# A change to a kernel

A Trainium2 kernel in raw Bass. Each change is traced through the code before it is run; then its result is given, and at the end why.

## The inputs

From the reference program:

~~~python
kernel_name = 'mk_vit_tower_cls_d1_tok_img768_r4_ede17e'
~~~

The reference program's inputs, by name, type and shape:

~~~text
x: float32 [128, 3, 84, 84]
cls_tok: float32 [1, 1, 192]
L0_tok_w0: float32 [12, 3, 3, 3]
L0_tok_s0: float32 [12]
L0_tok_b0: float32 [12]
L0_tok_wdw: float32 [588, 1, 3, 3]
L0_tok_sdw: float32 [588]
L0_tok_bdw: float32 [588]
L0_tok_wpw: float32 [588, 12, 1, 1]
L0_tok_spw: float32 [588]
L0_tok_bpw: float32 [588]
L0_tok_w1: float32 [48, 12, 4, 4]
L0_tok_s1: float32 [48]
L0_tok_b1: float32 [48]
L0_tok_w2: float32 [48, 48, 2, 2]
L0_tok_s2: float32 [48]
L0_tok_b2: float32 [48]
L0_tok_w3: float32 [192, 48, 2, 2]
L0_tok_s3: float32 [192]
L0_tok_b3: float32 [192]
L0_attn_W_attn: float32 [192, 576]
L0_attn_b_attn: float32 [576]
L0_attn_W_proj: float32 [192, 192]
L0_attn_b_proj: float32 [192]
L0_ffn_norm1_w: float32 [192]
L0_ffn_norm1_b: float32 [192]
L0_ffn_qkv_w: float32 [576, 192]
L0_ffn_qkv_b: float32 [576]
L0_ffn_proj_w: float32 [192, 192]
L0_ffn_proj_b: float32 [192]
L0_ffn_norm2_w: float32 [192]
L0_ffn_norm2_b: float32 [192]
L0_ffn_w_gate: float32 [192, 8]
L0_ffn_W1: float32 [8, 192, 768]
L0_ffn_b1: float32 [8, 768]
L0_ffn_W2: float32 [8, 768, 192]
L0_ffn_b2: float32 [8, 192]
~~~

## The kernel

This version passes the check below. Parts that the changes do not touch are left out, as marked.

~~~python
from contextlib import ExitStack
import concourse.bass as bass
from concourse import mybir
# ... lines 4 to 9 stand in the diff
NIMG, CIN, HW = 128, 3, 84
G7, RH = 7, 12
NREG = G7 * G7
C1, C2, E = 12, 48, 192
RG = 10
NGRP = 5
BI = 16
# ... lines 17 to 19 left out
SPS = 2 * NGRP
LANES = RG * C1
WIN = RH + 2
LINE = BI * WIN
GRPR = [RG] * (NGRP - 1) + [NREG - RG * (NGRP - 1)]
CH = 2 * BI * RH
NTOK = 26
HEADS, HD = 12, 16
# ... lines 28 to 33 stand in the diff
    shape = list(a.shape)
    shape[dim] = n
# ... lines 36 to 41 stand in the diff
    return 2 * CPB * i + CPB * b + CPB - 2 + part
def vit_tower(nc, A, out):
    def all_patches(i, k, u):
        full, part = (sum(32 * GRPR[t % NGRP] for t in range(m) if t % 2 == u) for m in (SPS, k))
        return full * i + part + 1
    with ExitStack() as ctx:
        def sb(name, shape, dt=F32, to=ctx):
            return to.enter_context(nc.sbuf_tensor(name, shape, dt))
        def sem(name):
            return ctx.enter_context(nc.semaphore(name))
        ident = sb("ident", [128, 128])
# ... lines 53 to 57 left out
        sin = sb("sin", [96, NTOK])
        iota8 = sb("iota8", [128, NEXP])
# ... lines 60 to 76 stand in the diff
        w0h = sb("w0h", [90, 3, LANES], F32R, to=conv)
        w0l = sb("w0l", [90, 3, LANES], F32R, to=conv)
        wpwh = sb("wpwh", [LANES, NGRP, LANES], F32R, to=conv)
# ... lines 80 to 96 left out
        whole = ExitStack()
        w0 = sb("w0", [90, 3, LANES], to=whole)
# ... lines 99 to 115 stand in the diff
        kbd = [sb(f"kbd{u}", [96, 2, 4, 6 * NTOK], to=att) for u in range(2)]
        P = [sb(f"P{u}", [128, HEADS, NTOK], to=att) for u in range(2)]
        PT = [sb(f"PT{u}", [104, 3, 128], to=att) for u in range(2)]
        vbd = [sb(f"vbd{u}", [104, 4, E], to=att) for u in range(2)]
# ... lines 120 to 138 stand in the diff
        w_built = sem("w_built")
        xin_loaded = sem("xin_loaded")
# ... lines 141 to 160 left out
        def load(dst, src):
            loads.append((dst, src))
        for dst, name in ((ident, "k_ident"), (regmask, "k_regmask"), (headmask, "k_headmask"), (vmask, "k_vmask"),
# ... lines 164 to 171 stand in the diff
        load(s3row[:], A["L0_tok_s3"].unsqueeze(0).broadcast_to([128, E]))
        load(b3row[:], A["L0_tok_b3"].unsqueeze(0).broadcast_to([128, E]))
# ... lines 174 to 203 left out
        proj_out = sem("proj_out")
        ps_cleared = sem("ps_cleared")
# ... lines 206 to 228 stand in the diff
            for u in range(2):
                sp.sem_inc(p_loaded[u], 1)
            for dst, src in loads:
                sp.dma_start(dst, src).then_inc(w_loaded, 16)
# ... lines 233 to 239 left out
            def shift_h1(i, b):
                sp.wait_ge(h1_done, 2 * i + b + 1)
                sp.dma_start(h1[64:128, 0:(21 * 21 - 1) * BI], h1[0:64, BI:21 * 21 * BI]
                             ).then_inc(h1_shifted, 16)
            def step(i, k):
                if k % NGRP == 1 and k > NGRP:
                    shift_h1(i, k // NGRP - 1)
                if not (isinstance(i, int) and SPS * i + k + 3 >= SPS * NSB):
                    sp.wait_ge(xl_done, 3 * (SPS * i + k + 3))
                    load_xin(i, k + 3)
                sp.wait_ge(gelu3_done, 3 * (SPS * i + k + 1) + 6)
                sp.wait_ge(conv1_steps, SPS * i + k + 1)
                for r in range(GRPR[k % NGRP]):
                    for h in range(2):
                        sp.dma_start(patches[k % 2][:, h, r, :], g3[r * C1 + 6 * h:r * C1 + 6 * h + 6, :, :]
                                     ).then_inc(p_loaded[k % 2], 16)
            sp.wait_ge(cleared, 1)
            load_xin(0, 0)
            for k in range(1, 3):
                sp.wait_ge(xl_done, 3 * k)
# ... lines 260 to 267 left out
            shift_h1(NSB - 1, 1)
            sp.wait_ge(conv3_mm, 1)
# ... lines 270 to 285 stand in the diff
                last = pool.memset(t[:], 0.0)
            last.then_inc(cleared, 1)
            pool.sem_inc(dl_done, 6)
            def low_of_input(i, k):
                n = SPS * i + k
                pool.wait_ge(xh_done, n + 1)
                for j in range(3):
                    y = slice(4 * j, 4 * j + 4)
                    pool.tensor_tensor(xl[:, y], xin[:, y], xh[:, y].bitcast(F32), ALU.subtract).then_inc(xl_done, 1)
# ... lines 295 to 301 left out
            def step(i, k):
                low_of_depthwise(i, k)
                if not (isinstance(i, int) and SPS * i + k + 2 >= SPS * NSB):
                    low_of_input(i, k + 2)
# ... lines 306 to 316 left out
            pool.memset(ot1[64:65, :, :], 1.0).then_inc(ones_set, 1)
            for a in range(2):
# ... lines 319 to 329 left out
                    last.then_inc(kbd_ready, 1)
                with pool.Fori(0, NITS // 2) as i:
# ... lines 332 to 337 stand in the diff
            pe.sem_inc(conv1_steps, 2)
            pe.sem_inc(conv2_blocks, 1)
            pe.sem_inc(down_mm, 1)
            pe.sem_inc(v_mm, 2)
            def conv0(i, k, first):
                n = SPS * i + k
                for j in range(3):
                    if first == 1:
# ... lines 346 to 400 left out
            def step(i, k):
                static = isinstance(i, int)
                pointwise(i, k, static and SPS * i + k == SPS * NSB - 1)
                if not (static and SPS * i + k + 2 >= SPS * NSB):
                    conv0(i, k + 2, None)
                if k % NGRP == 1 and k > NGRP:
                    conv2(i, k // NGRP - 1)
                if not (static and SPS * i + k == 0):
                    conv1(i, k - 1)
# ... lines 410 to 439 left out
            def attention(a):
# ... lines 441 to 515 left out
                for n, (s, m) in enumerate(pairs):
                    if a or n >= 2:
                        pe.wait_ge(proj_out, len(pairs) * a + n - 1)
# ... lines 519 to 530 left out
            for s in range(NTOK):
                for h in range(2):
# ... lines 533 to 576 stand in the diff
            act.wait_ge(cleared, 1)
            act.sem_inc(gelu3_done, 6)
# ... lines 579 to 585 stand in the diff
                if not first:
                    act.wait_ge(pw_done, 3 * (n - 1) + 6)
                for j in range(3):
                    act.wait_ge(conv0_done, 3 * n + j + 1)
                    act.activation(g0[u][:, 4 * j + 1:4 * j + 5, :, 1:RH + 1].rearrange("p y i x -> p (y i) x"),
                                   ps[0:LANES, 2 * j:2 * j + 2, 0:CH], ACT.Gelu,
                                   bias=sb0[:, 1:2], scale=sb0[:, 0:1]).then_inc(gelu0_done, 1)
            def high_of_input(i, k):
# ... lines 594 to 597 left out
                act.copy(xh[:], xin[:]).then_inc(xh_done, 1)
            def gelu_dw(i, k):
                n = SPS * i + k
                act.wait_ge(dw_done, n + 1)
                def gelu_rows(j):
                    y = slice(4 * j, 4 * j + 4)
                    act.activation(acc[k % 2][:, y], acc[k % 2][:, y], ACT.Gelu,
                                   bias=sbdw[:, 1, k % NGRP:k % NGRP + 1]).then_inc(gelud_done, 1)
# ... lines 606 to 616 left out
            def gelu3(i, k):
                n = SPS * i + k
                act.wait_ge(p_loaded[1 - k % 2], all_patches(i, k, 1 - k % 2))
                for j in range(3):
                    act.wait_ge(pw_done, 3 * n + j + 1 + 6)
                    src = ps[0:LANES, 2 * j:2 * j + 2, 0:CH].rearrange("p c (l x) -> p c l x", x=RH)
                    dst = g3[:].rearrange("p (y x) (a b i) -> p a b y i x", y=4, a=3, b=3)
                    for b in range(3):
                        last = act.activation(dst[:, j, b], src[:, :, :, 4 * b:4 * b + 4], ACT.Gelu,
                                              bias=bpw[:, k % NGRP:k % NGRP + 1])
# ... lines 627 to 651 left out
            def step(i, k):
                static = isinstance(i, int)
                gelu_dw(i, k)
                more = not (static and SPS * i + k + 2 >= SPS * NSB)
                if more:
                    high_of_input(i, k + 2)
                if not (static and SPS * i + k < 2):
                    gelu1(i, k - 2)
                gelu3(i, k)
                if more:
                    gelu0(i, k + 2, False)
                if k % NGRP == 1 and k > NGRP:
                    gelu2(i, k // NGRP - 1)
# ... lines 665 to 681 left out
            def turn_tokens(a):
                for n, (h, s, m) in enumerate(quads):
# ... lines 684 to 688 left out
                    else:
                        act.activation(dst, src, ACT.Identity, scale=lnwb[:, 2 * a - 2, h:h + 1],
                                       bias=lnwb[:, 2 * a - 1, h:h + 1]).then_inc(tr_out, 1)
            def attention(a):
# ... lines 693 to 703 left out
                def gather(t, sub):
                    for h in range(2):
                        src = NT[:, h, :, bass.ds(t * BI + 4 * sub, 4)].rearrange("p s i -> p i s")
                        last = act.copy(xg[sub % 2][:, h].rearrange("p i (c s) -> p i c s", c=4), bc(src, 2, 4))
                    last.then_inc(xg_ready, 1)
                def turn(t, u, final):
                    for sub in range(4):
# ... lines 711 to 720 left out
                        at = t * BI + 4 * sub
# ... lines 722 to 724 left out
                        act.activation(ot1[0:64, :, bass.ds(at, 4)],
                                       ps[0:64, 7, 104:208].rearrange("p (j q) -> p q j", j=4),
                                       ACT.Identity).then_inc(o_out, 1)
# ... lines 728 to 734 left out
                act.activation(P[0][:], P[0][:], ACT.Exp, scale=HD ** -0.5).then_inc(s_exp, 1)
# ... lines 736 to 746 left out
            attention(1)
            std(3)
# ... lines 749 to 770 stand in the diff
            def link(ins):
                links[0] += 1
# ... lines 773 to 778 stand in the diff
            link(dve.tensor_tensor(pwrep[:], pwrep[:], spwrep[:], ALU.mult))
            for g in range(NGRP):
# ... lines 781 to 789 left out
            for h in range(2):
                src = wa[0][:, h, 0:2 * E].rearrange("p (n e) -> p n e", e=2)
# ... lines 792 to 796 left out
            dve.sem_inc(pw_done, 6)
            dve.sem_inc(qk_out, 2)
# ... lines 799 to 805 stand in the diff
                dve.wait_ge(gelu0_done, 3 * (n + 1))
                dve.wait_ge(dl_done, 3 * (n - 1) + 6)
                o = acc[u][:].rearrange("p y (i x) -> p (y i) x", x=RH)
                for t in range(9):
                    dy, dx = divmod(t, 3)
                    src = g0[u][:, dy:dy + RH, :, dx:dx + RH].rearrange("p y i x -> p (y i) x")
                    if t == 0:
                        ins = dve.tensor_scalar(o, src, wdw[:, g, 0:1], None, ALU.mult)
                    else:
                        dve.wait_ge(dwtap, 8 * n + t)
                        ins = dve.scalar_tensor_tensor(o, src, wdw[:, g, t:t + 1], o, ALU.mult, ALU.add)
# ... lines 817 to 820 left out
            for n, (s, m) in enumerate(pairs):
                dve.wait_ge(conv3_mm, n + 1)
                a = max(s, 1)
                dve.tensor_tensor(H[:, a:s + m, :], ps[:, n % 4, (a - s) * E:m * E].rearrange("p (t e) -> p t e", e=E),
                                  bc(b3row[:], 1, s + m - a), ALU.add).then_inc(h_ready, 1)
            dve.wait_ge(h_ready, len(pairs))
# ... lines 827 to 845 left out
            def attention(a):
# ... lines 847 to 905 left out
                for n, (s, m) in enumerate(pairs):
                    dve.wait_ge(proj_mm, len(pairs) * a + n + 1)
# ... lines 908 to 911 left out
                dve.wait_ge(proj_out, len(pairs) * (a + 1))
            layernorm(0, H, N)
            attention(0)
            layernorm(1, H, X)
# ... lines 916 to 921 stand in the diff
                last = dve.max(top[:, s, :], logits[:, s, :])
            link(last)
            for s in range(NTOK):
                last = dve.max_index(topi[:, s, :], top[:, s, :], logits[:, s, :])
            link(last)
            link(dve.tensor_copy(topf[:], topi[:, :, 0:2]))
# ... lines 928 to 960 stand in the diff
    reg = np.zeros((LANES, 2 * RG), f)
# ... lines 962 to 969 left out
    k["k_causal"] = np.where(np.arange(NTOK)[None, :] <= q[:, None], 0, -1e30).astype(f)
    inv = (f(1) / np.power(f(10000), np.arange(0, HD, 2, dtype=f) / f(HD))).astype(f)
# ... lines 972 to 977 stand in the diff
    a = a.reshape((NREG * C1,) + tail)
    a = np.concatenate([a, np.zeros((NGRP * LANES - NREG * C1,) + tail, a.dtype)])
# ... lines 980 to 1027 left out
def kernel(**inputs):
# ... lines 1029 to 1033 left out
    arrays, A = {}, {}
# ... lines 1035 to 1038 left out
        A[name] = nc.dram_tensor(f"in_{name}_dram", a.shape, _mybir.dt.from_np(a.dtype), kind="ExternalInput").ap()
# ... lines 1040 to 1043 left out
~~~

## The check

Each version is built for the chip and then run in the instruction-level simulator with its race detector on. The run must end, and the outputs must be finite and agree with the reference within bounds. A version can fail by a data race, a semaphore race, a deadlock, NaN or inf, wrong values, a read of memory that it has not written, or a refusal by the build. The simulator fills memory that was never written with NaN and refuses most reads of bytes that still belong to an earlier tile. The race detector takes semaphore waits and drains, with what follows from them, as order. Queue order serves between TensorE's matmuls and transposes, except in the row-tile case below; on another engine it does not order a compute instruction's write after an earlier compute instruction's read, whatever the distance. It also counts as data races, when nothing orders them, two engines on one PSUM bank and 32-partition quadrant, reads included; two matmuls from different row tiles of one tiling mode into one bank and quadrant; and two Pool instructions in which different Q7 cores both read or both write the same 16 partitions, the cores being counted from each operand's start partition. A wait on an engine's compute instruction covers its earlier compute instructions. Most reads of SBUF or PSUM bytes last written under another tensor's name are refused, padding included.

## Change 1, to the kernel above

~~~diff
--- before.py
+++ after.py
@@ -4,6 +4,8 @@
 F32 = mybir.dt.float32
 F32R = mybir.dt.float32r
 U32 = mybir.dt.uint32
+I32 = mybir.dt.int32
+BF16 = mybir.dt.bfloat16
 ACT = mybir.ActivationFunctionType
 ALU = mybir.AluOpType
 AX_X = mybir.AxisListType.X
@@ -28,6 +30,20 @@
 NEXP, HID = 8, 768
 HC = HID // 128
 EPS = 1e-5
+TOPK = 2
+SLOTS = TOPK * NIMG * NTOK
+ET = 256
+ECAP = NIMG * NTOK + ET
+TILES = (SLOTS + NEXP * (ET - 1)) // ET
+MAXT = NIMG * NTOK // ET
+R_BASE = 0
+R_STEP = R_BASE + NEXP
+R_TILE = R_STEP + MAXT
+R_TRI = R_TILE + TILES
+R_ID = R_TRI + NEXP * NEXP
+R_FILL = R_ID + NTOK
+R_ALL = R_FILL + 2
+CMB = [(0, 7), (7, 7), (14, 6), (20, 6)]
 CONSTS = ["k_ident", "k_regmask", "k_headmask", "k_vmask", "k_causal", "k_cos", "k_sin", "k_iota"]
 def bc(ap, dim, n):
     a = ap.unsqueeze(dim)
@@ -36,6 +52,21 @@
     return a.broadcast_to(shape)
 CPS = [-(-r // 3) for r in GRPR]
 CPB = sum(CPS) + 2
+def at(table, t):
+    return table[0:1, t:t + 1] if isinstance(t, int) else table[0:1, bass.ds(t, 1)]
+def run_tiles(eng, step):
+    for v in range(2):
+        step(0, v)
+    whole = (TILES - 2) // 4
+    with eng.Fori(0, whole) as i:
+        for v in range(2, 6):
+            step(i, v)
+    for v in range(4 * whole + 2, TILES + 2):
+        step(0, v)
+def inside(i, v):
+    return not isinstance(i, int) or v < TILES
+def started(i, v):
+    return not isinstance(i, int) or v >= 0
 def conv1_chunk(i, k, c):
     return 2 * CPB * i + CPB * (k // NGRP) + sum(CPS[:k % NGRP]) + c
 def conv2_chunk(i, b, part):
@@ -60,17 +91,21 @@
         sb0 = sb("sb0", [LANES, 2])
         sb1 = sb("sb1", [128, 2])
         sb2 = sb("sb2", [128, 2])
-        w3 = sb("w3", [128, 2, E])
-        s3row = sb("s3row", [128, E])
-        b3row = sb("b3row", [128, E])
-        wa = [sb(f"wa{a}", [97, 2, 3 * E]) for a in range(2)]
-        wrot = sb("wrot", [97, 2, 2 * E])
-        wp0 = [sb(f"wp0_{a}", [128, E]) for a in range(2)]
-        wp1 = [sb(f"wp1_{a}", [65, E]) for a in range(2)]
         lnwb = sb("lnwb", [96, 4, 2])
         wg = sb("wg", [96, 2, NEXP])
-        b2 = sb("b2", [NEXP, E])
         b1t = sb("b1t", [128, NEXP * HC])
+        route = sb("route", [128, R_ALL])
+        upper = sb("upper", [128, 128], BF16)
+        ones = sb("ones", [128, 128], BF16)
+        g12 = sb("g12", [128, TOPK, NTOK])
+        tok = ExitStack()
+        w3 = sb("w3", [128, 2, E], to=tok)
+        s3row = sb("s3row", [128, E], to=tok)
+        b3row = sb("b3row", [128, E], to=tok)
+        wa = [sb(f"wa{a}", [97, 2, 3 * E], to=tok) for a in range(2)]
+        wrot = sb("wrot", [97, 2, 2 * E], to=tok)
+        wp0 = [sb(f"wp0_{a}", [128, E], to=tok) for a in range(2)]
+        wp1 = [sb(f"wp1_{a}", [65, E], to=tok) for a in range(2)]
         conv = ExitStack()
         h2 = sb("h2", [128, 50, NIMG], to=conv)
         w0rep = sb("w0rep", [90, 3, C1], to=conv)
@@ -99,17 +134,12 @@
         wpw = sb("wpw", [LANES, NGRP, LANES], to=whole)
         whole.close()
         h1 = sb("h1", [128, 21 * 21 * BI], to=conv)
+        upper_f = sb("upper_f", [128, 128], to=conv)
         conv.close()
-        ot0 = sb("ot0", [128, NTOK, NIMG])
-        ot1 = sb("ot1", [65, NTOK, NIMG])
-        H = sb("H", [128, NTOK, E])
-        X = sb("X", [128, NTOK, E])
-        N = sb("N", [128, NTOK, E])
-        NT = sb("NT", [97, 2, NTOK, NIMG])
-        stats = sb("stats", [128, NTOK, 6])
-        mv = sb("mv", [128, NTOK, 2])
-        rstd = sb("rstd", [128, NTOK])
-        att = ExitStack()
+        H = ctx.enter_context(nc.sbuf_tensor("H", [128, NTOK, E], F32, side="right"))
+        att = tok
+        ot0 = sb("ot0", [128, NTOK, NIMG], to=att)
+        ot1 = sb("ot1", [65, NTOK, NIMG], to=att)
         xg = [sb(f"xg{u}", [97, 2, 4, 4 * NTOK], to=att) for u in range(2)]
         qkT = [sb(f"qkT{u}", [96, 4, BI, NTOK], to=att) for u in range(2)]
         rope = [sb(f"rope{u}", [96, 2, BI, NTOK], to=att) for u in range(2)]
@@ -120,19 +150,59 @@
         smax = sb("smax", [128, HEADS], to=att)
         ssum = sb("ssum", [128, HEADS], to=att)
         srec = sb("srec", [128, HEADS], to=att)
+        NT = sb("NT", [97, 2, NTOK, NIMG], to=att)
+        X = sb("X", [128, NTOK, E], to=att)
+        XS = sb("XS", [128, NTOK, E + 1], to=att)
+        N = XS[:, :, 0:E]
+        stats = sb("stats", [128, NTOK, 6], to=att)
+        mv = sb("mv", [128, NTOK, 2], to=att)
+        rstd = sb("rstd", [128, NTOK], to=att)
+        logits = sb("logits", [128, NTOK, NEXP], to=att)
+        top = sb("top", [128, NTOK, 8], to=att)
+        topi = sb("topi", [128, NTOK, 8], U32, to=att)
+        topf = sb("topf", [128, NTOK, 2], to=att)
+        gg = sb("gg", [128, 2, NTOK], to=att)
+        oneh = [sb(f"oneh{j}", [128, NTOK, NEXP], to=att) for j in range(TOPK)]
+        chosen = sb("chosen", [128, NTOK + 1, NEXP], BF16, to=att)
+        rank = sb("rank", [128, NTOK + 1, NEXP], to=att)
+        posf = sb("posf", [128, TOPK, NTOK], to=att)
+        pos = sb("pos", [128, TOPK, NTOK], I32, to=att)
+        id2 = sb("id2", [128, NTOK], I32, to=att)
+        filler = sb("filler", [128, 2, E + 1], to=att)
+        full = sb("full", [128, NEXP, MAXT], to=att)
+        ntile = sb("ntile", [128, NEXP], to=att)
+        square = sb("square", [128, NEXP, NEXP], to=att)
+        tend = sb("tend", [128, NEXP], to=att)
+        lastt = sb("lastt", [128, 1], to=att)
+        tilek = sb("tilek", [128, TILES], to=att)
+        past = sb("past", [128, TILES, NEXP], to=att)
+        tilef = sb("tilef", [128, 2, TILES], to=att)
         att.close()
-        ew1 = [sb(f"ew1_{u}", [96, 2, HID]) for u in range(2)]
-        ew2 = [sb(f"ew2_{u}", [128, HC, E]) for u in range(2)]
+        tile_e = sb("tile_e", [128, TILES], I32)
+        tile_r = sb("tile_r", [128, TILES], I32)
+        fill_r = sb("fill_r", [128, NEXP], I32)
+        back = ExitStack()
+        Y = sb("Y", [128, NTOK, TOPK, E], to=back)
+        back.close()
+        W1 = sb("W1", [96, NEXP, 2 * HID])
+        W2 = sb("W2", [128, NEXP, HC * E])
+        xt = [sb(f"xt{u}", [128, 2, E + 1]) for u in range(2)]
+        dest = [sb(f"dest{v}", [128, 2], I32) for v in range(4)]
+        xf = [sb(f"xf{u}", [96, 2, ET]) for u in range(2)]
+        xfh = [sb(f"xfh{u}", [96, 2, ET], F32R) for u in range(2)]
+        xfl = [sb(f"xfl{u}", [96, 2, ET], F32R) for u in range(2)]
+        w1h = [sb(f"w1h{u}", [96, 2, HID], F32R) for u in range(2)]
+        w1l = [sb(f"w1l{u}", [96, 2, HID], F32R) for u in range(2)]
+        w2h = [sb(f"w2h{u}", [128, HC, E], F32R) for u in range(2)]
+        w2l = [sb(f"w2l{u}", [128, HC, E], F32R) for u in range(2)]
         b1e = [sb(f"b1e{u}", [128, HC]) for u in range(2)]
-        hT = [sb(f"hT{u}", [128, HC, 512]) for u in range(2)]
-        logits = sb("logits", [128, NTOK, NEXP])
-        top = sb("top", [128, NTOK, 8])
-        topi = sb("topi", [128, NTOK, 8], U32)
-        topf = sb("topf", [128, NTOK, 2])
-        gg = sb("gg", [128, 4, NTOK])
-        oneh = sb("oneh", [128, NTOK, NEXP])
-        gates = sb("gates", [128, NTOK, NEXP])
-        gT = sb("gT", [NEXP, NTOK, 128])
+        b2e = [sb(f"b2e{u}", [128, E]) for u in range(2)]
+        hf = sb("hf", [128, 3, 2 * ET])
+        hh = [sb(f"hh{u}", [128, 3, 2 * ET], F32R) for u in range(2)]
+        hl = [sb(f"hl{u}", [128, 3, 2 * ET], F32R) for u in range(2)]
+        yt = [sb(f"yt{u}", [128, 2, E]) for u in range(2)]
+        sorted_x = nc.dram_tensor("sorted_x", (NEXP * ECAP, E + 1), F32).ap()
+        results = nc.dram_tensor("results", (SLOTS + 2 * 128, E), F32).ap()
         ps = ctx.enter_context(nc.psum_tensor("ps", [128, 8, 512], F32))
         w_loaded = sem("w_loaded")
         cleared = sem("cleared")
@@ -164,8 +234,10 @@
                           (causal, "k_causal"), (cos, "k_cos"), (sin, "k_sin"), (iota8, "k_iota"),
                           (w0rep, "w0"), (sb0, "sb0"), (wdw, "wdw"), (sbdw, "sbdw"), (pwrep, "wpw"), (spwrep, "spw"),
                           (bpw, "bpw"), (w1, "w1"), (sb1, "sb1"), (w2, "w2"), (sb2, "sb2"), (w3, "w3"),
-                          (wa[0], "wa0"), (wa[1], "wa1"), (lnwb, "lnwb"), (wg, "wg"), (b2, "L0_ffn_b2"), (b1t, "b1")):
+                          (wa[0], "wa0"), (wa[1], "wa1"), (lnwb, "lnwb"), (wg, "wg"), (route, "k_route"),
+                          (b1t, "b1")):
             load(dst[:], A[name])
+        load(upper_f[:], A["k_upper"])
         for a in range(2):
             load(wp0[a][:], A[f"wp{a}"][0:128])
             load(wp1[a][:], A[f"wp{a}"][128:193])
@@ -206,23 +278,42 @@
         lg_mm = sem("lg_mm")
         e_ready = sem("e_ready")
         e_exp = sem("e_exp")
-        gates_ready = sem("gates_ready")
-        gt_mm = sem("gt_mm")
-        gt_out = sem("gt_out")
-        b2_mm = sem("b2_mm")
-        b2_out = sem("b2_out")
-        ew_loaded = [sem(f"ew_loaded{u}") for u in range(2)]
+        chosen_ready = sem("chosen_ready")
+        rank_mm = sem("rank_mm")
+        ids_ready = sem("ids_ready")
+        pos_ready = sem("pos_ready")
+        sorted_x_in = sem("sorted_x_in")
+        tiles_ready = sem("tiles_ready")
+        filled = sem("filled")
+        x_added = sem("x_added")
+        w_resident = sem("w_resident")
+        xt_loaded = [sem(f"xt_loaded{u}") for u in range(2)]
+        b2_loaded = [sem(f"b2_loaded{u}") for u in range(2)]
+        xT_mm = sem("xT_mm")
+        xf_done = sem("xf_done")
+        x_steps = sem("x_steps")
+        x_done = sem("x_done")
+        w1h_done = sem("w1h_done")
+        w1l_done = sem("w1l_done")
+        w1_turn = sem("w1_turn")
+        dest_kept = sem("dest_kept")
+        w2_steps = sem("w2_steps")
+        w2_done = sem("w2_done")
         b1_here = sem("b1_here")
         up_mm = sem("up_mm")
-        up_out = sem("up_out")
+        gelu_done = sem("gelu_done")
+        h_steps = sem("h_steps")
+        h_done = sem("h_done")
         down_mm = sem("down_mm")
-        down_out = sem("down_out")
-        exp_done = sem("exp_done")
+        y_ready = sem("y_ready")
+        y_turn = sem("y_turn")
+        y_out = sem("y_out")
+        y_back = [sem(f"y_back{c}") for c in range(len(CMB))]
+        combined = sem("combined")
         stored = sem("stored")
         pairs = [(s, min(2, NTOK - s)) for s in range(0, NTOK, 2)]
         quads = [(h, s, min(4, NTOK - s)) for h in range(2) for s in range(0, NTOK, 4)]
         NQ = len(quads)
-        ebl = [(s, min(4, NTOK - s)) for s in range(0, NTOK, 4)]
         NITS = NIMG // BI
         @block.sync
         def _(sp):
@@ -270,16 +361,45 @@
             sp.dma_start(H[:, 0, :], A["cls_tok"].rearrange("a b d -> (a b) d").broadcast_to([128, E])
                          ).then_inc(cls_loaded, 16)
             sp.wait_ge(proj_out, 2 * len(pairs))
-            with sp.Fori(0, NEXP // 2) as i:
-                for u in range(2):
-                    sp.wait_ge(exp_done, 2 * i + u + 1)
-                    sp.dma_start(ew1[u][:].rearrange("p h n -> p (h n)"), A["W1"][bass.ds(2 * i + u, 1)].rearrange("e p n -> (e p) n")
-                                 ).then_inc(ew_loaded[u], 16)
-                    sp.dma_start(ew2[u][:].rearrange("p h n -> p (h n)"), A["W2"][bass.ds(2 * i + u, 1)].rearrange("e p n -> (e p) n")
-                                 ).then_inc(ew_loaded[u], 16)
-            sp.wait_ge(down_out, NEXP * len(pairs) + 2)
-            sp.dma_start(out, H[:]).then_inc(stored, 16)
-            sp.wait_ge(stored, 16)
+            for e in range(NEXP):
+                sp.dma_start(W1[:, e, :], A["W1"][e]).then_inc(w_resident, 16)
+                sp.dma_start(W2[:, e, :], A["W2"][e]).then_inc(w_resident, 16)
+            sp.wait_ge(tiles_ready, 1)
+            for e in range(NEXP):
+                r = sp.value_load(fill_r[0:1, e:e + 1], min_val=0, max_val=NEXP * ECAP - ET)
+                sp.dma_start(sorted_x[bass.ds(r, ET), :].rearrange("(a p) c -> p a c", p=128), filler[:]
+                             ).then_inc(filled, 16)
+            def load_rows(i, v):
+                t = 4 * i + v
+                r = sp.value_load(at(tile_r, t), min_val=0, max_val=NEXP * ECAP - ET)
+                src = sorted_x[bass.ds(r, ET), :].rearrange("(a p) c -> p a c", p=128)
+                if v >= 2:
+                    sp.wait_ge(xT_mm, t - 1)
+                    sp.wait_ge(dest_kept, t - 1)
+                sp.dma_start(xt[v % 2][:], src).then_inc(xt_loaded[v % 2], 16)
+            def load_b2(i, v):
+                t = 4 * i + v
+                e = sp.value_load(at(tile_e, t), min_val=0, max_val=NEXP - 1)
+                src = A["L0_ffn_b2"][bass.ds(e, 1), :].broadcast_to([128, E])
+                if v >= 2:
+                    sp.wait_ge(y_ready, t - 1 + 2)
+                sp.dma_start(b2e[v % 2][:], src).then_inc(b2_loaded[v % 2], 16)
+            sp.wait_ge(sorted_x_in, 16 * TOPK * NTOK)
+            sp.wait_ge(filled, 16 * NEXP)
+            sp.wait_ge(x_added, 1)
+            load_rows(0, 0)
+            load_rows(0, 1)
+            run_tiles(sp, lambda i, v: (load_rows(i, v + 2) if inside(i, v + 2) else None,
+                                        load_b2(i, v) if inside(i, v) else None))
+            sp.wait_ge(y_out, 32 * TILES + 64)
+            sp.wait_ge(up_mm, 3 * TILES)
+            by_token = results[0:SLOTS].rearrange("(b t j) e -> b t j e", b=NIMG, j=TOPK)
+            for c, (s, m) in enumerate(CMB):
+                sp.dma_start(Y[:, s:s + m], by_token[:, s:s + m]).then_inc(y_back[c], 16)
+            for c, (s, m) in enumerate(CMB):
+                sp.wait_ge(combined, c + 1)
+                sp.dma_start(out[:, s:s + m, :], H[:, s:s + m, :]).then_inc(stored, 16)
+            sp.wait_ge(stored, 16 * len(CMB))
         @block.gpsimd
         def _(pool):
             for t in (xin, g0[0], g0[1]):
@@ -332,6 +452,40 @@
                     for u in range(2):
                         for sub in range(4):
                             keys(2 * i + u, u, sub)
+            for j in range(TOPK):
+                pool.wait_ge(ids_ready, j + 1)
+                pool.wait_ge(pos_ready, j + 1)
+                for s in range(NTOK):
+                    pool.indirect_dma_start(sorted_x[:], bass.IndirectOffsetOnAxis(ap=pos[:, j, s:s + 1], axis=0),
+                                            XS[:, s, :], None).then_inc(sorted_x_in, 16)
+                if j == 0:
+                    pool.wait_ge(sorted_x_in, 16 * NTOK)
+                    pool.tensor_copy(XS.bitcast(I32)[:, :, E:E + 1], id2[:].unsqueeze(2)).then_inc(ids_ready, 1)
+            def w1_low(i, v):
+                t = 4 * i + v
+                e = pool.value_load(at(tile_e, t), min_val=0, max_val=NEXP - 1)
+                for h in range(2):
+                    pool.wait_ge(w1h_done, 2 * t + h + 1)
+                    pool.sem_inc(w1_turn, 1)
+                    pool.tensor_tensor(w1l[v % 2][:, h, :], W1[:, bass.ds(e, 1), h * HID:(h + 1) * HID].rearrange("p a n -> p (a n)"),
+                                       w1h[v % 2][:, h, :].bitcast(F32), ALU.subtract).then_inc(w1l_done, 1)
+            def scatter(i, v):
+                t = 4 * i + v
+                pool.wait_ge(y_ready, t + 1 + 2)
+                pool.sem_inc(y_turn, 1)
+                pool.wait_ge(y_out, 32 * t + 64)
+                pool.sem_inc(y_turn, 1)
+                for a in range(2):
+                    pool.indirect_dma_start(results[:], bass.IndirectOffsetOnAxis(ap=dest[v % 4][:, a:a + 1], axis=0),
+                                            yt[v % 2][:, a, :], None).then_inc(y_out, 16)
+            pool.wait_ge(w_resident, 32 * NEXP)
+            pool.wait_ge(sorted_x_in, 16 * TOPK * NTOK)
+            pool.wait_ge(filled, 16 * NEXP)
+            pool.wait_ge(x_added, 1)
+            pool.wait_ge(tiles_ready, 1)
+            w1_low(0, 0)
+            run_tiles(pool, lambda i, v: (w1_low(i, v + 1) if inside(i, v + 1) else None,
+                                          scatter(i, v - 2) if started(i, v - 2) else None))
         @block.tensor
         def _(pe):
             pe.wait_ge(w_built, 1)
@@ -533,44 +687,55 @@
                     last = pe.matmul(ps[:, 0, s * NEXP:(s + 1) * NEXP], NT[0:96, h, s, :], wg[:, h, :],
                                      start=(h == 0), stop=(h == 1))
             last.then_inc(lg_mm, 1)
-            pe.wait_ge(gates_ready, 1)
-            for n, (s, m) in enumerate(ebl):
-                if n >= 2:
-                    pe.wait_ge(gt_out, n - 1)
-                for t in range(m):
-                    last = pe.transpose(ps[0:NEXP, 1 + n % 2, t * 128:(t + 1) * 128], gates[:, s + t, :], ident[:])
-                last.then_inc(gt_mm, 1)
-            pe.wait_ge(gt_out, len(ebl))
-            for n, (s, m) in enumerate(pairs):
-                if n >= 2:
-                    pe.wait_ge(b2_out, n - 1)
-                for t in range(m):
-                    last = pe.matmul(ps[:, 3 + n % 2, t * E:(t + 1) * E], gT[:, s + t, :], b2[:], start=True, stop=True)
-                last.then_inc(b2_mm, 1)
-            with pe.Fori(0, NEXP // 2) as i:
-                for u in range(2):
-                    pe.wait_ge(ew_loaded[u], 32 * (i + 1))
-                    for n, (s, m) in enumerate(ebl):
-                        w = (n + u) % 2
-                        for c in range(HC):
-                            q = (u * len(ebl) + n) * HC + c
-                            pe.wait_ge(up_out, 2 * len(ebl) * HC * i + q + 1)
-                            for h in range(2):
-                                last = pe.matmul(ps[:, q % 3, 0:m * 128], ew1[u][:, h, c * 128:(c + 1) * 128],
-                                                 NT[0:96, h, s:s + m, :], start=(h == 0), stop=(h == 1))
-                            last.then_inc(up_mm, 1)
-                        pe.wait_ge(up_out, 2 * len(ebl) * HC * i + q + 4)
-                        for p in range(0, m, 2):
-                            d = u * len(pairs) + (s + p) // 2
-                            pe.wait_ge(down_out, 2 * len(pairs) * i + d + 1)
-                            for t in range(2):
-                                for c in range(HC):
-                                    last = pe.matmul(ps[:, 3 + d % 2, t * E:(t + 1) * E],
-                                                     hT[w][:, c, (p + t) * 128:(p + t + 1) * 128], ew2[u][:, c, :],
-                                                     start=(c == 0), stop=(c == HC - 1))
-                            last.then_inc(down_mm, 1)
-                    pe.wait_ge(down_mm, len(pairs) * (2 * i + u + 1) + 1)
-                    pe.sem_inc(exp_done, 1)
+            pe.wait_ge(chosen_ready, 1)
+            pe.matmul(ps[:, 6, 0:(NTOK + 1) * NEXP], upper[:], chosen[:].rearrange("p t e -> p (t e)"),
+                      start=True, stop=False)
+            for s in range(NTOK):
+                last = pe.matmul(ps[:, 6, (s + 1) * NEXP:(NTOK + 1) * NEXP].rearrange("p (t e) -> p t e", e=NEXP),
+                                 ones[:], bc(chosen[:, s, :], 1, NTOK - s), start=False, stop=(s == NTOK - 1))
+            last.then_inc(rank_mm, 1)
+            def turn_rows(i, v):
+                t = 4 * i + v
+                pe.wait_ge(xt_loaded[v % 2], 16 * (2 * i + v // 2 + 1))
+                pe.wait_ge(xf_done, t + 1)
+                for h in range(2):
+                    for a in range(2):
+                        last = pe.transpose(ps[0:96, 5, h * ET + a * 128:h * ET + (a + 1) * 128],
+                                            xt[v % 2][:, a, 96 * h:96 * h + 96], ident[:])
+                last.then_inc(xT_mm, 1)
+            def up(i, v):
+                t, u = 4 * i + v, v % 2
+                pe.wait_ge(w1l_done, 2 * t + 2)
+                pe.wait_ge(x_done, t + 1)
+                for p in range(3):
+                    pe.wait_ge(gelu_done, 3 * t + p + 1)
+                    for c in range(2):
+                        o = ps[:, p, c * ET:(c + 1) * ET]
+                        at_c = slice((2 * p + c) * 128, (2 * p + c + 1) * 128)
+                        for h in range(2):
+                            pe.matmul(o, w1h[u][:, h, at_c], xfh[u][:, h, :], start=(h == 0), stop=False)
+                            pe.matmul(o, w1h[u][:, h, at_c], xfl[u][:, h, :], start=False, stop=False)
+                            last = pe.matmul(o, w1l[u][:, h, at_c], xfh[u][:, h, :], start=False, stop=(h == 1))
+                    last.then_inc(up_mm, 1)
+            def down(i, v):
+                t, u = 4 * i + v, v % 2
+                pe.wait_ge(w2_done, t + 1)
+                pe.wait_ge(y_ready, t + 1)
+                for p in range(3):
+                    pe.wait_ge(h_done, 3 * t + p + 1 + 3)
+                for a in range(2):
+                    o = ps[:, 3 + u, a * E:(a + 1) * E]
+                    for c in range(HC):
+                        cols = slice((c % 2) * ET + a * 128, (c % 2) * ET + (a + 1) * 128)
+                        hi, lo = hh[u][:, c // 2, cols], hl[u][:, c // 2, cols]
+                        pe.matmul(o, hi, w2h[u][:, c, :], start=(c == 0), stop=False)
+                        pe.matmul(o, hi, w2l[u][:, c, :], start=False, stop=False)
+                        last = pe.matmul(o, lo, w2h[u][:, c, :], start=False, stop=(c == HC - 1))
+                last.then_inc(down_mm, 1)
+            turn_rows(0, 0)
+            run_tiles(pe, lambda i, v: (turn_rows(i, v + 1) if inside(i, v + 1) else None,
+                                        up(i, v) if inside(i, v) else None,
+                                        down(i, v - 1) if started(i, v - 1) and inside(i, v - 1) else None))
         @block.scalar
         def _(act):
             act.wait_ge(w_loaded, ALL_LOADED)
@@ -579,7 +744,6 @@
             act.sem_inc(c12_out, 1)
             act.sem_inc(pt_out, 1)
             act.sem_inc(o_out, 1)
-            act.sem_inc(up_out, 3)
             def gelu0(i, k, first):
                 n = SPS * i + k
                 u = k % 2
@@ -749,22 +913,56 @@
             turn_tokens(2)
             act.wait_ge(e_ready, 1)
             act.activation(gg[:, 1, :], gg[:, 0, :], ACT.Exp).then_inc(e_exp, 1)
-            for n, (s, m) in enumerate(ebl):
-                act.wait_ge(gt_mm, n + 1)
-                act.activation(gT[:, s:s + m, :], ps[0:NEXP, 1 + n % 2, 0:m * 128], ACT.Identity).then_inc(gt_out, 1)
-            with act.Fori(0, NEXP // 2) as i:
-                for u in range(2):
-                    act.copy(b1e[u][:], b1t[:, bass.ds((2 * i + u) * HC, HC)]).then_inc(b1_here, 1)
-                    act.wait_ge(b1_here, 2 * i + u + 1)
-                    for n, (s, m) in enumerate(ebl):
-                        w = (n + u) % 2
-                        before = max(s - 4, 0) // 2 if n else 0
-                        act.wait_ge(down_mm, len(pairs) * (2 * i + u) + before + 1)
-                        for c in range(HC):
-                            q = (u * len(ebl) + n) * HC + c
-                            act.wait_ge(up_mm, 2 * len(ebl) * HC * i + q + 1)
-                            act.activation(hT[w][:, c, 0:m * 128], ps[:, q % 3, 0:m * 128], ACT.Gelu,
-                                           bias=b1e[u][:, c:c + 1]).then_inc(up_out, 1)
+            def w1_high(i, v):
+                t, u = 4 * i + v, v % 2
+                e = act.value_load(at(tile_e, t), min_val=0, max_val=NEXP - 1)
+                if v >= 2:
+                    act.wait_ge(up_mm, 3 * t - 3)
+                    act.wait_ge(cleared, 1)
+                for h in range(2):
+                    act.copy(w1h[u][:, h, :], W1[:, bass.ds(e, 1), h * HID:(h + 1) * HID].rearrange("p a n -> p (a n)")
+                             ).then_inc(w1h_done, 1)
+                if v >= 2:
+                    act.wait_ge(gelu_done, 3 * t)
+                    act.wait_ge(cleared, 1)
+                act.copy(b1e[u][:], b1t[:, bass.ds(e * HC, HC)]).then_inc(b1_here, 1)
+            def out_of_turn(i, v):
+                t, u = 4 * i + v, v % 2
+                act.wait_ge(xT_mm, t + 1)
+                if v >= 2:
+                    act.wait_ge(x_done, t - 1)
+                for h in range(2):
+                    last = act.activation(xf[u][:, h, :], ps[0:96, 5, h * ET:(h + 1) * ET], ACT.Identity,
+                                          scale=lnwb[:, 2, h:h + 1], bias=lnwb[:, 3, h:h + 1])
+                last.then_inc(xf_done, 1)
+            def gelu(i, v, p):
+                t, u = 4 * i + v, v % 2
+                if p == 0:
+                    act.wait_ge(b1_here, t + 1)
+                act.wait_ge(up_mm, 3 * t + p + 1)
+                act.wait_ge(h_done, 3 * t + p + 1)
+                for c in range(2):
+                    last = act.activation(hf[:, p, c * ET:(c + 1) * ET], ps[:, p, c * ET:(c + 1) * ET], ACT.Gelu,
+                                          bias=b1e[u][:, 2 * p + c:2 * p + c + 1])
+                last.then_inc(gelu_done, 1)
+            act.wait_ge(w_resident, 32 * NEXP)
+            act.wait_ge(sorted_x_in, 16 * TOPK * NTOK)
+            act.wait_ge(filled, 16 * NEXP)
+            act.wait_ge(x_added, 1)
+            act.wait_ge(tiles_ready, 1)
+            w1_high(0, 0)
+            out_of_turn(0, 0)
+            def act_step(i, v):
+                if inside(i, v + 1):
+                    w1_high(i, v + 1)
+                if inside(i, v):
+                    gelu(i, v, 0)
+                if inside(i, v + 1):
+                    out_of_turn(i, v + 1)
+                if inside(i, v):
+                    gelu(i, v, 1)
+                    gelu(i, v, 2)
+            run_tiles(act, act_step)
         @block.vector
         def _(dve):
             links = [0]
@@ -773,6 +971,8 @@
                 ins.then_inc(chain, 1)
                 dve.wait_ge(chain, links[0])
             dve.wait_ge(w_loaded, ALL_LOADED)
+            dve.tensor_copy(upper[:], upper_f[:])
+            dve.memset(ones[:], 1.0)
             for dx in range(3):
                 dve.tensor_tensor(w0[:, dx, :].rearrange("p (r c) -> p r c", r=RG),
                                   bc(w0rep[:, dx, :], 1, RG), bc(regmask[0:90, 0:RG], 2, C1), ALU.mult)
@@ -799,7 +999,11 @@
             dve.sem_inc(s_out, 2)
             dve.sem_inc(s_mm, 2)
             dve.sem_inc(v_out, 2)
-            dve.sem_inc(exp_done, 2)
+            dve.sem_inc(xf_done, 1)
+            dve.sem_inc(gelu_done, 3)
+            dve.sem_inc(h_done, 3)
+            dve.sem_inc(y_ready, 2)
+            dve.sem_inc(y_out, 64)
             def depthwise(i, k):
                 n = SPS * i + k
                 u, g = k % 2, k % NGRP
@@ -916,6 +1120,12 @@
             layernorm(2, X, N)
             attention(1)
             layernorm(3, X, N)
+            dve.memset(filler[:], 0.0)
+            link(dve.memset(chosen[:], 0.0))
+            dve.tensor_copy(filler.bitcast(I32)[:, :, E:E + 1], route[:, R_FILL:R_FILL + 2].unsqueeze(2))
+            dve.tensor_scalar(id2[:], route[:, R_ID:R_ID + NTOK], 1.0, None, ALU.add)
+            link(dve.tensor_copy(XS.bitcast(I32)[:, :, E:E + 1], route[:, R_ID:R_ID + NTOK].unsqueeze(2)))
+            dve.sem_inc(ids_ready, 1)
             dve.wait_ge(lg_mm, 1)
             link(dve.tensor_copy(logits[:], ps[:, 0, 0:NTOK * NEXP].rearrange("p (s e) -> p s e", e=NEXP)))
             for s in range(NTOK):
@@ -928,33 +1138,109 @@
             link(dve.tensor_tensor(gg[:, 0, :], top[:, :, 1], top[:, :, 0], ALU.subtract))
             dve.sem_inc(e_ready, 1)
             dve.wait_ge(e_exp, 1)
+            def table(at, n):
+                return route[:, at:at + n]
+            for j in range(TOPK):
+                last = dve.tensor_tensor(oneh[j][:], bc(iota8[:], 1, NTOK), bc(topf[:, :, j], 2, NEXP), ALU.is_equal)
+            link(last)
+            link(dve.tensor_tensor(chosen[:, 0:NTOK, :], oneh[0][:], oneh[1][:], ALU.add))
+            dve.sem_inc(chosen_ready, 1)
+            dve.wait_ge(rank_mm, 1)
+            link(dve.tensor_tensor(rank[:], ps[:, 6, 0:(NTOK + 1) * NEXP].rearrange("p (t e) -> p t e", e=NEXP),
+                                   bc(table(R_BASE, NEXP), 1, NTOK + 1), ALU.add))
+            for j in range(TOPK):
+                link(dve.tensor_tensor(oneh[j][:], oneh[j][:], rank[:, 0:NTOK, :], ALU.mult))
+                link(dve.tensor_reduce(posf[:, j, :], oneh[j][:], AX_X, ALU.add))
+                link(dve.tensor_copy(pos[:, j, :], posf[:, j, :]))
+                dve.sem_inc(pos_ready, 1)
+            link(dve.tensor_copy(fill_r[:], rank[:, NTOK, :]))
+            link(dve.tensor_tensor(ntile[:], rank[:, NTOK, :], table(R_BASE, NEXP), ALU.subtract))
+            link(dve.tensor_tensor(full[:], bc(ntile[:], 2, MAXT), bc(table(R_STEP, MAXT), 1, NEXP), ALU.is_gt))
+            link(dve.tensor_reduce(ntile[:], full[:], AX_X, ALU.add))
+            link(dve.tensor_tensor(square[:], bc(ntile[:], 1, NEXP),
+                                   table(R_TRI, NEXP * NEXP).rearrange("p (e f) -> p e f", e=NEXP), ALU.mult))
+            link(dve.tensor_reduce(tend[:], square[:], AX_X, ALU.add))
+            link(dve.tensor_scalar(lastt[:], tend[:, NEXP - 1:NEXP], -1.0, None, ALU.add))
+            link(dve.tensor_scalar(tilek[:], table(R_TILE, TILES), lastt[:, 0:1], None, ALU.min))
+            link(dve.tensor_tensor(past[:], bc(tilek[:], 2, NEXP), bc(tend[:], 1, TILES), ALU.is_ge))
+            link(dve.tensor_reduce(tilef[:, 0, :], past[:], AX_X, ALU.add))
+            link(dve.tensor_copy(tile_e[:], tilef[:, 0, :]))
+            link(dve.tensor_tensor(past[:], past[:], bc(ntile[:], 1, TILES), ALU.mult))
+            link(dve.tensor_reduce(tilef[:, 1, :], past[:], AX_X, ALU.add))
+            link(dve.tensor_tensor(tilek[:], tilek[:], tilef[:, 1, :], ALU.subtract))
+            link(dve.tensor_scalar(tilek[:], tilek[:], float(ET), None, ALU.mult))
+            link(dve.scalar_tensor_tensor(tilek[:], tilef[:, 0, :], float(ECAP), tilek[:], ALU.mult, ALU.add))
+            link(dve.tensor_copy(tile_r[:], tilek[:]))
+            dve.sem_inc(tiles_ready, 1)
+            dve.wait_ge(e_exp, 1)
             link(dve.tensor_scalar(gg[:, 0, :], gg[:, 1, :], 1.0, None, ALU.add))
-            link(dve.reciprocal(gg[:, 2, :], gg[:, 0, :]))
-            link(dve.tensor_tensor(gg[:, 3, :], gg[:, 1, :], gg[:, 2, :], ALU.mult))
-            link(dve.tensor_tensor(gates[:], bc(iota8[:], 1, NTOK), bc(topf[:, :, 0], 2, NEXP), ALU.is_equal))
-            link(dve.tensor_tensor(gates[:], gates[:], bc(gg[:, 2, :], 2, NEXP), ALU.mult))
-            link(dve.tensor_tensor(oneh[:], bc(iota8[:], 1, NTOK), bc(topf[:, :, 1], 2, NEXP), ALU.is_equal))
-            link(dve.tensor_tensor(oneh[:], oneh[:], bc(gg[:, 3, :], 2, NEXP), ALU.mult))
-            link(dve.tensor_tensor(gates[:], gates[:], oneh[:], ALU.add))
-            dve.sem_inc(gates_ready, 1)
+            link(dve.reciprocal(g12[:, 0, :], gg[:, 0, :]))
+            link(dve.tensor_tensor(g12[:, 1, :], gg[:, 1, :], g12[:, 0, :], ALU.mult))
             link(dve.tensor_tensor(H[:], H[:], X[:], ALU.add))
-            for n, (s, m) in enumerate(pairs):
-                dve.wait_ge(b2_mm, n + 1)
-                dve.tensor_tensor(H[:, s:s + m, :], H[:, s:s + m, :],
-                                  ps[:, 3 + n % 2, 0:m * E].rearrange("p (t e) -> p t e", e=E), ALU.add
-                                  ).then_inc(b2_out, 1)
-            dve.wait_ge(b2_out, len(pairs))
-            dve.sem_inc(down_out, 2)
-            with dve.Fori(0, NEXP // 2) as i:
-                for u in range(2):
-                    for n, (s, m) in enumerate(pairs):
-                        d = u * len(pairs) + n
-                        dve.wait_ge(down_mm, 2 * len(pairs) * i + d + 2)
-                        for t in range(m):
-                            last = dve.scalar_tensor_tensor(H[:, s + t, :], ps[:, 3 + d % 2, t * E:(t + 1) * E],
-                                                            gates[:, s + t, bass.ds(2 * i + u, 1)], H[:, s + t, :],
-                                                            ALU.mult, ALU.add)
-                        last.then_inc(down_out, 1)
+            dve.sem_inc(x_added, 1)
+            def y_copy(i, v):
+                t, u = 4 * i + v, v % 2
+                dve.wait_ge(down_mm, t + 1)
+                dve.wait_ge(b2_loaded[u], 16 * (2 * i + v // 2 + 1))
+                dve.wait_ge(y_out, 32 * t - 32 + 64)
+                dve.tensor_tensor(yt[u][:], ps[:, 3 + u, 0:2 * E].rearrange("p (a e) -> p a e", a=2),
+                                  bc(b2e[u][:], 1, 2), ALU.add).then_inc(y_ready, 1)
+            def split_w2(i, v):
+                t, u = 4 * i + v, v % 2
+                e = dve.value_load(at(tile_e, t), min_val=0, max_val=NEXP - 1)
+                src = W2[:, bass.ds(e, 1), :].rearrange("p a n -> p (a n)")
+                if v >= 2 or not isinstance(i, int):
+                    dve.wait_ge(down_mm, t - 1)
+                dve.tensor_copy(w2h[u][:].rearrange("p c e -> p (c e)"), src).then_inc(w2_steps, 1)
+                dve.wait_ge(w2_steps, t + 1)
+                dve.tensor_tensor(w2l[u][:].rearrange("p c e -> p (c e)"), src,
+                                  w2h[u][:].rearrange("p c e -> p (c e)").bitcast(F32), ALU.subtract).then_inc(w2_done, 1)
+            def split_h(i, v, p):
+                t, u = 4 * i + v, v % 2
+                dve.wait_ge(gelu_done, 3 * t + p + 1 + 3)
+                dve.tensor_copy(hh[u][:, p], hf[:, p]).then_inc(h_steps, 1)
+                dve.wait_ge(h_steps, 3 * t + p + 1)
+                dve.tensor_tensor(hl[u][:, p], hf[:, p], hh[u][:, p].bitcast(F32), ALU.subtract).then_inc(h_done, 1)
+            def split_x(i, v):
+                t, u = 4 * i + v, v % 2
+                dve.wait_ge(xf_done, t + 1 + 1)
+                if v >= 2 or not isinstance(i, int):
+                    dve.wait_ge(up_mm, 3 * t - 3)
+                dve.tensor_copy(xfh[u][:], xf[u][:]).then_inc(x_steps, 1)
+                dve.wait_ge(x_steps, t + 1)
+                dve.tensor_tensor(xfl[u][:], xf[u][:], xfh[u][:].bitcast(F32), ALU.subtract).then_inc(x_done, 1)
+            def keep_dest(i, v):
+                t, u = 4 * i + v, v % 2
+                dve.wait_ge(xt_loaded[u], 16 * (2 * i + v // 2 + 1))
+                if v >= 2:
+                    dve.wait_ge(y_out, 32 * t - 96 + 64)
+                dve.tensor_copy(dest[v % 4][:].unsqueeze(2), xt[u].bitcast(I32)[:, :, E:E + 1]).then_inc(dest_kept, 1)
+            dve.wait_ge(w_resident, 32 * NEXP)
+            dve.wait_ge(sorted_x_in, 16 * TOPK * NTOK)
+            dve.wait_ge(filled, 16 * NEXP)
+            keep_dest(0, 0)
+            split_x(0, 0)
+            def dve_step(i, v):
+                if started(i, v - 2):
+                    y_copy(i, v - 2)
+                if inside(i, v):
+                    split_w2(i, v)
+                    split_h(i, v, 0)
+                if inside(i, v + 1):
+                    keep_dest(i, v + 1)
+                    split_x(i, v + 1)
+                if inside(i, v):
+                    split_h(i, v, 1)
+                    split_h(i, v, 2)
+            run_tiles(dve, dve_step)
+            for c, (s, m) in enumerate(CMB):
+                dve.wait_ge(y_back[c], 16)
+                for j in range(TOPK):
+                    for t in range(s, s + m):
+                        last = dve.scalar_tensor_tensor(H[:, t, :], Y[:, t, j, :], g12[:, j, t:t + 1], H[:, t, :],
+                                                        ALU.mult, ALU.add)
+                    link(last)
+                dve.sem_inc(combined, 1)
 def shape_constants(np):
     f = np.float32
     k = {"k_ident": np.eye(128, dtype=f)}
@@ -972,6 +1258,15 @@
     fr = (np.arange(NTOK, dtype=f)[:, None] * inv[None, :]).astype(f)
     for name, fn in (("k_cos", np.cos), ("k_sin", np.sin)):
         k[name] = np.ascontiguousarray(np.tile(np.repeat(fn(fr), 2, axis=-1).T, (6, 1)).astype(f))
+    r = np.zeros((128, R_ALL), f)
+    r[:, R_BASE:R_STEP] = ECAP * np.arange(NEXP)
+    r[:, R_STEP:R_TILE] = ET * np.arange(MAXT)
+    r[:, R_TILE:R_TRI] = np.arange(TILES)
+    r[:, R_TRI:R_ID] = np.tri(NEXP, dtype=f).ravel()
+    r[:, R_ID:R_FILL] = TOPK * (NTOK * np.arange(128)[:, None] + np.arange(NTOK)[None, :])
+    r[:, R_FILL:] = SLOTS + np.arange(128)[:, None] + 128 * np.arange(2)[None, :]
+    k["k_route"] = r
+    k["k_upper"] = np.triu(np.ones((128, 128), f), 1)
     k["k_iota"] = np.tile(np.arange(NEXP, dtype=f), (128, 1))
     return k
 def by_group(np, a, *tail):
~~~

### Trace

1. Hunks in order.
- Constants: SLOTS=6656, ET=256, ECAP=3584, TILES=(6656+2040)//256=33, MAXT=13.
- `run_tiles`: steps v=0,1; `Fori(0,7)` with v=2..5 (t=2..29); static v=30..34.
- SBUF: attention weights move to stack `tok`; `H` goes to side "right"; `XS` with `N` as a view; routing tiles; expert buffers `W1`, `W2`, `xt`, `dest`, splits, `hf`, `hh`, `hl`, `yt`; `Y` aliases `W1`; DRAM `sorted_x`, `results`.
- New loads and semaphores.
- sp: weights, filler, row and bias loads, gather into `Y`, stores.
- pool: scatters, `w1_low`, `scatter`.
- pe: rank matmuls in bank 6, `turn_rows` bank 5, `up` banks 0-2, `down` banks 3-4.
- act: `w1_high`, `out_of_turn`, `gelu`.
- dve: presets, routing, splits, `y_copy`, combine.
- Host: `k_route`, `k_upper`.

2. `down_mm` preset. Among the unchanged lines at the top of the pe block stands `pe.sem_inc(down_mm, 1)`; the diff does not remove it. The old waits counted it: `dve.wait_ge(down_mm, 2 * len(pairs) * i + d + 2)` needs 2 for the first group. The new `down` adds 1 per tile, so after `down(t)` the value is t+2, and t+1 before it.

3. `y_copy` against that count. It waits `dve.wait_ge(down_mm, t + 1)`. For t=0 the wait is 1, met by the preset alone. For t=10 it is 11, met by `down(9)`. For t=32 it is 33, met by `down(31)`. Does something else place the read of `ps[:, 3 + u, 0:2 * E]` after `down(t)`?
- `b2_loaded[u]`: `load_b2(0)` follows only sp's earlier waits; `load_b2(t)` waits `y_ready >= t+1`, which is `y_copy(t-2)` after the preset 2.
- `y_out >= 32t+32`: preset 64 meets t=0 and t=1; later it means `scatter(t-2)`.
- Earlier DVE waits. `y_copy(0)` runs first in `dve_step` v=2. In step v=1 DVE waited `gelu_done >= 3+2+4 = 9`, so gelu(1,2) and `up(1)` are done, and `xf_done >= 4` for `split_x(2)`, so `turn_rows(2)` is done.
- PE order: step 1 issues `turn_rows(2)`, `up(1)`, `down(0)`. So `down(0)` comes after everything DVE has observed of PE.
None covers `down(0)`. In general `y_copy(t)` has seen `up(t+1)`, and `down(t)` follows it. The first trip is lowered from static step v=2 inside the loop at i=0, so it always executes.

4. What follows. The PE writes to bank 3, all 128 partitions, and the DVE read of the same bank have no order in either direction: `down(0)` waits `y_ready >= 1`, met by the preset. The Trainium skill, PSUM, says two engines on one bank and quadrant collide, reads included, and the check counts it. Timing matters too. `down(0)` needs `h_done >= 6`, reached in DVE's step 0, and `up(1)` before it; DVE then must wait for three gelu groups and split them before `y_copy(0)`. `down(0)` is 36 matmuls and probably ends in that time, so the values may be right while the order is missing. That is a data race rather than wrong numbers.

5. Does the same offset trip a semaphore race earlier? `split_w2` waits `down_mm >= t-1` only for v>=2 or inside the loop, and comes after `y_copy(0)` in step 2. For t=2 it waits 1, intended as `down(0)` done before `w2h[0]` is overwritten; the preset meets it. That is a second unordered pair, a write after PE's read. `down_mm` is incremented only from the PE queue, by one each time, so value 1 belongs to the preset without ambiguity. Lines left out might use `down_mm` again; the printed ones do not.

6. SBUF aliasing before that point. `W1` is 8×1536×4 = 49,152 B and `W2` 8×1152×4 = 36,864 B, loaded after `proj_out >= 26`. They lie over the start of the `tok` stack: `w3` 1,536, rows 1,536, `wa` 9,216, `wrot` 3,072, `wp` 3,072 (18,432), `ot0`/`ot1` 26,624 (45,056), `xg` 6,656, `qkT` 13,312, `rope` 6,656, `kbd` 9,984 (81,664), `P` 2,496, `PT` 3,072 (87,232), `vbd` 6,144 (93,376). The weights end near 86,016 plus about 300 B of tables, below `NT`, `X` and `XS`, which stay live. `tile_e`, `tile_r`, `fill_r` sit over `w3`, long dead. The other expert buffers overlay `PT`, `vbd`, `NT`, `X`, `XS` and routing tiles; their writers wait `sorted_x_in` and `filled`, and all but DVE, which adds `X` into `H` itself, wait `x_added`.

7. Expert-phase total: 86,016 + `xt` 3,088 + `xf`/`xfh`/`xfl` 12,288 + `w1h`/`w1l` 24,576 + `w2h`/`w2l` 18,432 + `b2e` 1,536 + `hf` 6,144 + `hh`/`hl` 24,576 + `yt` 3,072 = 179,728, plus `H` 19,968, about 199,800 B. Fixed tiles are partly left out; roughly 12 KiB remain under 208 KiB. The conv-phase total cannot be formed.

8. Rank matmuls. The first has `start=True` over columns 0:216 of bank 6; the 26 others add onto columns whose bits it set. The inputs are 0 and 1 in bf16, exact. `upper[k,m]=1` for k<m counts earlier partitions; the `ones` terms add all earlier tokens; row 26 holds totals. Positions stay below 28,672, exact in fp32. `upper` and `ones` reach PE through linked DVE waits and `chosen_ready`.

9. `ids_ready`. DVE's increment gives 1; pool's copy after `sorted_x_in >= 416` gives 2, which j=1 waits for. All 26 scatters have finished reading `XS` by then. `id2` is covered by the link after it.

10. Filler. For expert e it writes rows base+count to base+count+255, at most 3328+255 < 3584, disjoint from the scattered rows, so every row of a loaded tile is written. Filler destinations 6656..6911 fit `results` with 6,912 rows; a repeated tile is ordered by `y_out >= 32t+64`.

11. Other counters. `gelu_done`: `up(t,p)` waits 3t+p+1, gelu(t-1,p) after preset 3. `h_done`: `down` waits 3t+p+4, `split_h(t,p)`. `xf_done`: `turn_rows(1)` waits 2, `out_of_turn(0)`. `xt_loaded`: i=0, v=6 gives 64, the fourth load of slot 0. `keep_dest(4)` waits 96, `scatter(0)`, the last reader of `dest[0]`. `b1e`: `w1_high(2)` waits 6, gelu(0,2). Each matches its preset. The final sp wait 1,120 equals 64+32×33.

12. Deadlock? `scatter(t)` needs `y_copy(t)` in step t+2; `keep_dest(t+4)` in step t+3 needs it; pool issues `w1_low(v+1)` first, needing `up(v-1)`, which depends on earlier steps only. The waits of steps 3 and 5 are too weak, never too strong. No cycle appears.

13. Weighing. The stale preset of `down_mm` leaves `y_copy(0)`'s read of bank 3 unordered against `down(0)` on every schedule, and `split_w2(2)` likewise. A read of unwritten memory is unlikely in bank 3, which attention used under the same name `ps`. A build refusal over register-offset operands or space is possible but not shown by the printed lines. The forecast is a data race at the first `y_copy`.

Verdict before the run: it fails with a data race (chance of passing: 8 in 100).

### Result

The version failed with a data race.

~~~text
PsumBankConflict: PSUM bank conflict (core 0): DVE READ(ps) and the earlier PE WRITE(ps) both use PSUM bank 3, partitions 0-31, and nothing orders them: the earlier instruction is PE instruction #6173 and engine DVE is only synchronized with PE instructions through #6137.
Prior Instruction I-7137 :  PE Matmult out=[dt.float32@ps_set+1728:[[4096, 128], [1, 192]]] in=[dt.float32r@w2h0_set+960:[[1152, 128], [1, 192]], dt.float32r@hl0_set+1408:[[1536, 128], [1, 128]]] start_tensor_calc=False stop_tensor_calc=True tile_size=(128, 128) tile_position=(0, 0)  update:S[down_mm]++1
Current Instruction I-12911 : DVE TensorTensor wait:S[y_out]>=R[DVE_tmp_12908] out=[dt.float32@yt0_set:[[384, 128], [1, 384]]] in=[dt.float32@ps_set+1536:[[4096, 128], [1, 384]], dt.float32@b2e0_set:[[192, 128], [0, 2], [1, 192]]] op=AluOpType.add  update:S[y_ready]++1
~~~

## Why change 1 failed

Another version passed the same check. Against the failing version (the hunks that bear on the fault; 6 others are left out):

~~~diff
--- before.py
+++ after.py
@@ -491,7 +492,6 @@
             pe.wait_ge(w_built, 1)
             pe.sem_inc(conv1_steps, 2)
             pe.sem_inc(conv2_blocks, 1)
-            pe.sem_inc(down_mm, 1)
             pe.sem_inc(v_mm, 2)
             def conv0(i, k, first):
                 n = SPS * i + k
~~~

The cause, from the code, is the leftover preset `pe.sem_inc(down_mm, 1)`. The earlier kernel counted it, as in `dve.wait_ge(down_mm, 2 * len(pairs) * i + d + 2)`. The new `y_copy` waits `dve.wait_ge(down_mm, t + 1)`, but with the preset `down(t)` brings the count to t+2. The wait is therefore met one tile early, and for t=0 by the preset alone.

The message fits. I-7137 writes `ps_set+1728` = 3×512+192 and increments `down_mm`: the last matmul of `down`, a=1, u=0. I-12911 writes `yt0` from `ps_set+1536`: `y_copy`, likely t=0. 6173−6137 = 36 = 2×6×3, the matmuls of one `down`, so DVE is likely synchronized only through `up(1)`.

The rule comes from the message and from the Trainium skill, PSUM, which agree: two engines on one bank and quadrant need an order between them.

The repair deletes the preset, so t+1 means `down(t)` is complete. This is a cure, since the increment sits on the last matmul. It also makes `dve.wait_ge(down_mm, t - 1)` in `split_w2` mean `down(t-2)`, so the trace's second fault is absent from the passing version. The deletion as the sole edit: not run.

A chip is exposed too: if the accesses overlap, that page gives a `PSUM_COLLISION` error and wrong read data; whether they overlap is not run.

The trace in hindsight. Steps 2 and 3 decided it: the preset makes t+1 reachable before `down(t)`, and no other wait covers `down(0)`. Step 4 named the bank and counted 36 matmuls, matching the gap in the message.

One false phrase, step 3: "static step v=2"; v=2 runs in `Fori` with i in a register, as the message's `R[DVE_tmp_12908]` shows, and the static steps are v=0,1 and 30..34. The other counts recompute correctly.

The result settles step 13's doubt: the build accepted the space and the register-offset operands. Step 5's pair on `w2h[0]` comes later and is not run. Steps 5 and 7 rested partly on left-out lines and said so; step 4's timing remark was a guess.

To carry over. When a change rewrites the producer and the waits of a semaphore but keeps its name, find every `sem_inc` preset of it in the unchanged lines and evaluate the first new wait with that preset added.
